# A change to a kernel

A Trainium2 kernel in Tile. Each change is traced through the code before it is run; then its result is given, and at the end why.

## The inputs

From the reference program:

~~~python
kernel_name = 'mk_cond_resid_d4_seqx_r4_9d0153'
~~~

The reference program's inputs, by name, type and shape:

~~~text
x: float32 [32, 64, 1024]
itok_B_78_3631: int32 [32]
itok_B_0_15: int32 [32]
itok_B_1_14: int32 [32]
itok_B_2_6: int32 [32]
L0_cond_log_dt: float32 [64]
L0_cond_C: float32 [64, 64, 2]
L0_cond_log_A_real: float32 [64, 64]
L0_cond_A_imag: float32 [64, 64]
L0_cond_D: float32 [64]
L1_cond_weight: float32 [16, 1024, 1024]
L2_cond_weight: float32 [16, 1024, 1024]
L3_cond_W_gate: float32 [2752, 1024]
L3_cond_W_up: float32 [2752, 1024]
L3_cond_W_down: float32 [1024, 2752]
L3_cond_A_gate: float32 [1, 16, 16, 1024]
L3_cond_B_gate: float32 [1, 16, 2752, 16]
L3_cond_A_up: float32 [1, 16, 16, 1024]
L3_cond_B_up: float32 [1, 16, 2752, 16]
L3_cond_A_down: float32 [1, 16, 16, 2752]
L3_cond_B_down: float32 [1, 16, 1024, 16]
~~~

## The kernel

This version passes the check below. Parts that the changes do not touch are left out, as marked.

~~~python
import math
from contextlib import ExitStack
import concourse.bass as bass
import concourse.tile as tile
from concourse import mybir
from concourse._compat import with_exitstack
F32 = mybir.dt.float32
F32R = mybir.dt.float32r
I32 = mybir.dt.int32
AF = mybir.ActivationFunctionType
ALU = mybir.AluOpType
SP = mybir.EngineType.SP
P = 128
B, H, L = 32, 64, 1024
NS = 64
KT = L // P
F = 2752
FT = F // P
TAIL = F - FT * P
R = 16
NE = 16
GB = 4
GT = GB * H
NG = B // GB
CHUNKS = (4, 8, 8, 8, 4)
TMAX = max(CHUNKS) * H
BLOCKS = (5, 4, 4, 4, 4)
NB = len(BLOCKS)
BMAX = max(BLOCKS)
FIRST = tuple(sum(BLOCKS[:k]) for k in range(NB))
ADW = BMAX * P
NQ = FT // 2 + 1
HG = 8
LQ = 32
KROW = P + L
TWO_PI = 2.0 * math.pi
MAGIC = 1.5 * 2.0**23
# ... lines 38 to 40 left out
LN2_HI = 0.693359375
LN2_LO = math.log(2.0) - LN2_HI
PI_IN = 3.1415925
CO_LVAL = 0
CO_PHI = CO_LVAL + 2 * LQ
CO_SGN = CO_PHI + 4
CO_POS = CO_SGN + 1
CO_GU = CO_POS + KT
CO_AD = CO_GU + 1
CO_BD = CO_AD + 1
CO_Q = CO_BD + 2
CO_K = CO_Q + NQ
CO_ID = CO_K + NB
CO_BM = CO_ID + P
CO_N = CO_BM + GT
@with_exitstack
def kernel_body(
    ctx: ExitStack,
    tc: tile.TileContext,
    consts: bass.AP,
    xt: bass.AP,
    xf: bass.AP,
    ssm: bass.AP,
    lens: bass.AP,
    ids: bass.AP,
    ids_lora: bass.AP,
# ... lines 67 to 76 left out
):
    nc = tc.nc
    starts = [sum(CHUNKS[:c]) for c in range(len(CHUNKS))]
    n_chunks = len(CHUNKS)
    cpool = ctx.enter_context(tc.tile_pool(name="cpool", bufs=1))
    xpool = ctx.enter_context(tc.tile_pool(name="xpool", bufs=2))
    wpool = ctx.enter_context(tc.tile_pool(name="wpool", bufs=W_BUFS))
    apool = ctx.enter_context(tc.tile_pool(name="apool", bufs=2))
    psum = ctx.enter_context(
        tc.tile_pool(name="psum", bufs=6, space=bass.MemoryType.PSUM)
    )
    psumy = ctx.enter_context(
        tc.tile_pool(name="psumy", bufs=1, space=bass.MemoryType.PSUM)
    )
    dram = ctx.enter_context(
        tc.tile_pool(name="dram", bufs=1, space=bass.MemoryType.DRAM)
    )
    def ps_tile(name):
        return psum.tile([P, 512], F32, tag="ps", name=name)
    cst = cpool.tile([P, CO_N], F32, tag="cst", name="cst")
    nc.sync.dma_start(cst, consts)
    ident = cst[:, CO_ID : CO_ID + P]
    bmask = cst[:, CO_BM : CO_BM + GT]
    def col(i):
        return cst[:, i : i + 1]
    ids_sb = cpool.tile([1, 2 * B], I32, tag="ids", name="ids_sb")
    nc.sync.dma_start(ids_sb, ids)
    il = cpool.tile([P, NG + n_chunks], I32, tag="il", name="il")
    nc.sync.dma_start(il, ids_lora)
    rows_gu = cpool.tile([P, NG], I32, tag="rgu", name="rows_gu")
    rows_bgu = cpool.tile([P, NG, NQ], I32, tag="rbgu", name="rows_bgu")
    rows_bd = cpool.tile([P, NG], I32, tag="rbd", name="rows_bd")
    rows_ad = cpool.tile([P, n_chunks, NB], I32, tag="rad", name="rows_ad")
    def lora_rows():
        gf = cpool.tile([P, NG], F32, tag="gf", name="gf")
        nc.vector.tensor_scalar(gf, il[:, :NG], float(R), col(CO_GU), ALU.mult, ALU.add)
        nc.vector.tensor_copy(rows_gu, gf)
        for g in range(NG):
            nc.vector.tensor_scalar(
                rows_bgu[:, g, :], cst[:, CO_Q : CO_Q + NQ], gf[:, g : g + 1], None, ALU.add
            )
        nc.vector.tensor_scalar(
            rows_bd, il[:, :NG], col(CO_BD), col(CO_BD + 1), ALU.mult, ALU.add
        )
        cf = cpool.tile([P, n_chunks], F32, tag="cf", name="cf")
        nc.vector.tensor_scalar(cf, il[:, NG:], float(R), col(CO_AD), ALU.mult, ALU.add)
        for c in range(n_chunks):
            nc.vector.tensor_scalar(
                rows_ad[:, c, :], cst[:, CO_K : CO_K + NB], cf[:, c : c + 1], None, ALU.add
            )
    xs = {}
    def x_tile(c):
        xs[c] = xpool.tile([P, KT, CHUNKS[c] * H], F32, tag="x", name=f"x{c}")
        return xs[c]
    def split(src, n, name):
        hi = wpool.tile([P, L], F32R, tag="hi", name=f"hi_{name}")
        lo = wpool.tile([P, L], F32R, tag="lo", name=f"lo_{name}")
        nc.scalar.copy(hi[:, :n], src)
        nc.vector.tensor_tensor(lo[:, :n], src, hi[:, :n], ALU.subtract)
        return hi, lo
    def load(src, n, name):
        raw = wpool.tile([P, L], F32, tag="raw", name=f"raw_{name}", bufs=RAW_BUFS)
        dst = raw[:, :n]
        if len(src.shape) == 3:
            dst = dst.rearrange("p (a b) -> p a b", a=src.shape[1])
        return raw, nc.sync.dma_start(dst, src)
    loads = []
    def adapter(w, layer, b):
        c = max(i for i in range(n_chunks) if starts[i] <= b)
        lo_col = (b - starts[c]) * H
        name = f"a{layer}_{b}"
        st = {}
        def begin():
            with ExitStack() as after:
                if len(loads) > 3:
                    after.enter_context(tc.issue_after(loads[-4]))
                st["e"] = nc.values_load(
                    ids_sb[0:1, layer * B + b : layer * B + b + 1],
                    engines=[SP],
                    min_val=0,
                    max_val=NE - 1,
                )
            cols = xs[c][:, :, lo_col : lo_col + H]
            hl = apool.tile([P, KT, 2, H], F32R, tag="hl", name=f"hl_{name}")
            nc.scalar.copy(hl[:, :, 0, :], cols)
            nc.vector.tensor_tensor(hl[:, :, 1, :], cols, hl[:, :, 0, :], ALU.subtract)
            st["hl"] = hl
            st["y"] = psumy.tile([P, L], F32, tag="y", name=f"y_{name}")
        def step(kt):
            if kt == 0:
                begin()
            raw, ld = load(
                w[bass.ds(st["e"], 1), :, kt * L : (kt + 1) * L].rearrange("e p f -> p (e f)"),
                L,
                f"{name}_{kt}",
            )
            if kt == KT - 1:
                loads.append(ld.ins)
            for part, wt in enumerate(split(raw, L, f"{name}_{kt}")):
                for o in range(2):
                    nc.tensor.matmul(
                        st["y"][:, o * 512 : (o + 1) * 512],
                        st["hl"][:, kt, :, :].rearrange("p s t -> p (s t)"),
                        wt[:, o * 512 : (o + 1) * 512],
                        start=(kt == 0 and part == 0),
                        stop=(kt == KT - 1 and part == 1),
                    )
            if kt == KT - 1:
                st["ysb"] = []
                for o in range(2):
                    ysb = apool.tile([P, 512], F32, tag="ysb", name=f"ysb_{name}_{o}", bufs=YSB_BUFS)
                    nc.scalar.copy(ysb, st["y"][:, o * 512 : (o + 1) * 512])
                    st["ysb"].append(ysb)
        def end():
            for o in range(2):
                ps = ps_tile(f"py_{name}_{o}")
                for i in range(4):
                    nc.tensor.transpose(
                        ps[:, i * P : (i + 1) * P],
                        st["ysb"][o][:, i * P : (i + 1) * P],
                        ident,
                    )
                pv = ps.rearrange("p (k s t) -> p k s t", k=4, s=2)
                cols = xs[c][:, 4 * o : 4 * o + 4, lo_col : lo_col + H]
                nc.vector.tensor_tensor(cols, pv[:, :, 0, :], cols, ALU.add)
                nc.vector.tensor_tensor(cols, pv[:, :, 1, :], cols, ALU.add)
        return [lambda kt=kt: step(kt) for kt in range(KT)], end
    def adapters(c):
        n = CHUNKS[c]
        order = []
        for i in range(n + 1):
            if i < n:
                order.append((w1, 0, starts[c] + i))
            if i > 0:
                order.append((w2, 1, starts[c] + i - 1))
        ready = None
        for w, layer, b in order:
            steps, end = adapter(w, layer, b)
            for i, s in enumerate(steps):
                s()
                if i == 1 and ready is not None:
                    ready()
                    ready = None
                yield
            if layer == 1 and b == starts[c] + n - 1:
                end()
            else:
                ready = end
    def ffn_pools():
        return ctx.enter_context(tc.tile_pool(name="fpool", bufs=1))
    def gather(table, index, width, tag, name, bufs):
        t = fpool.tile([P, width], F32, tag=tag, name=name, bufs=bufs)
        nc.gpsimd.indirect_dma_start(
            out=t,
            out_offset=None,
            in_=table,
            in_offset=bass.IndirectOffsetOnAxis(ap=index, axis=0),
        )
        return t
    def ffn(c):
        T = CHUNKS[c] * H
        G = T // GT
        g0 = starts[c] // GB
        x_c = xs[c]
        fhi = fpool.tile([P, KT, TMAX], F32R, tag="fhi", name=f"fhi_{c}")
        flo = fpool.tile([P, KT, TMAX], F32R, tag="flo", name=f"flo_{c}")
        for b in range(CHUNKS[c]):
            cols = slice(b * H, (b + 1) * H)
            nc.scalar.copy(fhi[:, :, cols], x_c[:, :, cols])
            nc.vector.tensor_tensor(
                flo[:, :, cols], x_c[:, :, cols], fhi[:, :, cols], ALU.subtract
            )
        def gcols(g):
            return slice(g * GT, (g + 1) * GT)
        lora = []
        for g in range(G):
            name = f"{c}_{g}"
            raw = gather(agu, rows_gu[:, g0 + g : g0 + g + 1], L, "gr", f"agu_{name}", 3)
            ahi = wpool.tile([P, L], F32R, tag="hi", name=f"aguh_{name}")
            alo = wpool.tile([P, L], F32R, tag="lo", name=f"agul_{name}")
            for q in range(0, KT, 4):
                ps = ps_tile(f"pa_{name}_{q}")
                for i in range(4):
                    nc.tensor.transpose(
# ... lines 261 to 277 left out
            tm = fpool.tile([P, GT], F32, tag="tm", name=f"tm_{name}")
            thi = fpool.tile([P, GT], F32R, tag=f"thi{g}", name=f"thi_{name}")
            tlo = fpool.tile([P, GT], F32R, tag=f"tlo{g}", name=f"tlo_{name}")
            tg = fpool.tile([P, GT], F32R, tag=f"tg{g}", name=f"tg_{name}")
            tu = fpool.tile([P, GT], F32R, tag=f"tu{g}", name=f"tu_{name}")
# ... lines 283 to 291 left out
        def bgu_piece(q):
            pieces = []
            for g in range(G):
# ... lines 295 to 298 left out
                sg = fpool.tile([P, 2 * P], F32R, tag=f"sg{g}", name=f"sg_{name}")
                su = fpool.tile([P, 2 * P], F32R, tag=f"su{g}", name=f"su_{name}")
# ... lines 301 to 305 left out
            return pieces
        def project(ps, hi, lo, n=P):
            for kt in range(KT):
                s = slice(kt * P, kt * P + n)
                for i, (wt, xx) in enumerate(((hi, fhi), (hi, flo), (lo, fhi))):
                    nc.tensor.matmul(
                        ps[:, :T],
                        wt[:, s],
                        xx[:, kt, :T],
                        start=(kt == 0 and i == 0),
                        stop=False,
                    )
        def lora_up(ps, g, pairs):
            for i, (wt, tt_) in enumerate(pairs):
                nc.tensor.matmul(
                    ps[:, gcols(g)], wt, tt_, start=False, stop=(g == G - 1 and i == len(pairs) - 1)
                )
        def down_rows(k):
            nj = BLOCKS[k] + (k == NB - 1)
            raw = gather(ad, rows_ad[:, c, k : k + 1], ADW, "gr", f"ad_{c}_{k}", 3)
            t = fpool.tile([P, BMAX, 2, 2, 64], F32R, tag="ads", name=f"ads_{c}_{k}")
# ... lines 327 to 345 left out
        acc = fpool.tile([P, TMAX], F32, tag="acc", name=f"acc_{c}")
        bts = bgu_piece(0)
        for k in range(NB):
            act = [
                fpool.tile([P, BMAX, TMAX], F32R, tag=f"act{i}", name=f"act{i}_{c}_{k}")
# ... lines 351 to 353 left out
            def gated(gate, up, n, ahi, alo, name):
                sg = fpool.tile([P, TMAX], F32, tag="sg", name=f"sgm_{name}", bufs=2)
                nc.scalar.activation(sg[:n, :T], gate, AF.Sigmoid)
                nc.vector.tensor_tensor(sg[:n, :T], sg[:n, :T], gate, ALU.mult)
                nc.vector.tensor_tensor(sg[:n, :T], sg[:n, :T], up, ALU.mult)
                nc.scalar.copy(ahi, sg[:n, :T])
                nc.vector.tensor_tensor(alo, sg[:n, :T], ahi, ALU.subtract)
# ... lines 361 to 391 left out
            if k == NB - 1:
# ... lines 393 to 397 left out
                for g in range(G):
                    thi, tlo, _, _ = lora[g]
                    sg, su = bts[g]
                    bh = fpool.tile([P, P], F32R, tag=f"bh{g}", name=f"bh_{c}_{g}")
                    bl = fpool.tile([P, P], F32R, tag=f"bl{g}", name=f"bl_{c}_{g}")
# ... lines 403 to 410 left out
                up = fpool.tile([P, TMAX], F32, tag="sg", name=f"upt_{c}", bufs=2)
# ... lines 412 to 440 left out
            if k == NB - 1:
                td = fpool.tile([P, TMAX], F32, tag="sg", name=f"td_{c}", bufs=2)
# ... lines 443 to 457 left out
            for ht in range(KT):
# ... lines 459 to 477 left out
                if k == NB - 1:
                    for g in range(G):
                        bh = fpool.tile(
                            [P, P], F32R, tag=f"bdh{g}", name=f"bdh_{c}_{ht}_{g}", bufs=2
                        )
                        bl = fpool.tile(
                            [P, P], F32R, tag=f"bdl{g}", name=f"bdl_{c}_{ht}_{g}", bufs=2
                        )
                        src = bdr[g][:, ht * P : (ht + 1) * P]
                        nc.scalar.copy(bh, src)
                        nc.vector.tensor_tensor(bl, src, bh, ALU.subtract)
                        lora_up(
                            ps,
# ... lines 491 to 495 left out
                        )
                nc.vector.tensor_tensor(x_c[:, ht, :], ps[:, :T], x_c[:, ht, :], ALU.add)
                if k == NB - 1:
                    nc.scalar.dma_start(
                        out[:, ht, starts[c] * H : starts[c] * H + T], x_c[:, ht, :]
                    )
                yield
    n_steps = 1 + 2 * FT + 1 + NB * KT
    spilled = convolution(tc, cst, xt, xf, ssm, lens, x_tile, ps_tile, dram, lora_rows, starts)
    for _ in adapters(0):
        pass
    fpool = ffn_pools()
    for c in range(n_chunks):
        other = iter(())
        n_other = 0
        if c + 1 < n_chunks:
            if c + 1 in spilled:
                nc.sync.dma_start(x_tile(c + 1), spilled[c + 1])
            other = adapters(c + 1)
            n_other = CHUNKS[c + 1] * 2 * KT
        done = 0
        for i, _ in enumerate(ffn(c)):
            want = min(n_other, (i + 1) * n_other // (n_steps - 2))
            while done < want:
                next(other)
                done += 1
        for _ in other:
            pass
RAW_BUFS = 6
W_BUFS = 5
YSB_BUFS = 2
def convolution(tc, cst, xt, xf, ssm, lens, x_tile, ps_tile, dram, lora_rows, starts):
    nc = tc.nc
    with ExitStack() as ctx:
        s1 = ctx.enter_context(tc.tile_pool(name="s1", bufs=1))
        s2 = ctx.enter_context(tc.tile_pool(name="s2", bufs=2))
        par = s1.tile([P, 6, H], F32, tag="par", name="par")
        nc.sync.dma_start(par, ssm)
        ln = s1.tile([P, B], I32, tag="len", name="ln")
        nc.sync.dma_start(ln, lens.partition_broadcast(P))
        aim, cre, cim, dskip = (par[:, i, :] for i in range(2, 6))
        n_small = [0]
        def small():
            n_small[0] += 1
            return s1.tile([P, H], F32, tag=f"sm{n_small[0]}", name=f"sm{n_small[0]}")
        def col(i):
            return cst[:, i : i + 1]
        def tt(o, a, b, op):
            nc.vector.tensor_tensor(o, a, b, op)
            return o
        def sine(theta, phi, turns, new):
            k, r = new("k"), new("r")
            nc.vector.tensor_scalar(k, theta, 1.0 / TWO_PI, turns, ALU.mult, ALU.add)
            nc.vector.tensor_scalar(k, k, MAGIC, MAGIC, ALU.add, ALU.subtract)
            nc.vector.scalar_tensor_tensor(r, k, -C1, theta, ALU.mult, ALU.add)
            nc.vector.scalar_tensor_tensor(r, k, -C2, r, ALU.mult, ALU.add)
            nc.vector.scalar_tensor_tensor(r, k, -C3, r, ALU.mult, ALU.add)
            nc.vector.tensor_scalar(r, r, phi, PI_IN, ALU.add, ALU.min)
            nc.vector.tensor_scalar(r, r, -PI_IN, None, ALU.max)
            s = new("s")
            nc.scalar.activation(s, r, AF.Sin)
            return s
        def exponential(v):
            n = v.shape[1]
            def new(name, dtype=F32):
                return s1.tile([P, n], dtype, tag=f"ex{name}", name=f"ex{name}")
            k, r, q, e = new("k"), new("r"), new("q"), new("e", I32)
            nc.vector.tensor_scalar(k, v, 1.0 / math.log(2.0), MAGIC, ALU.mult, ALU.add)
            nc.vector.tensor_scalar(k, k, MAGIC, -126.0, ALU.subtract, ALU.max)
            nc.vector.tensor_scalar(k, k, 127.0, None, ALU.min)
            nc.vector.scalar_tensor_tensor(r, k, -LN2_HI, v, ALU.mult, ALU.add)
            nc.vector.scalar_tensor_tensor(r, k, -LN2_LO, r, ALU.mult, ALU.add)
            nc.vector.tensor_scalar(q, r, 1.0 / math.factorial(8), None, ALU.mult)
            for i in range(7, 0, -1):
                nc.vector.scalar_tensor_tensor(
                    q, q, 1.0 / math.factorial(i), r, ALU.add, ALU.mult
                )
            nc.vector.tensor_scalar(e, k, 127.0, None, ALU.add)
            nc.vector.tensor_scalar(e, e, 23, None, ALU.logical_shift_left)
            nc.vector.scalar_tensor_tensor(
                k, q, 1.0, e.bitcast(F32), ALU.add, ALU.mult
            )
            return k
        x, y = small(), small()
        ex = exponential(par[:, 0:2, :].rearrange("p i h -> p (i h)"))
        dt, ea = ex[:, :H], ex[:, H:]
        nc.vector.scalar_tensor_tensor(x, ea, -1.0, dt, ALU.mult, ALU.mult)
        tt(y, aim, dt, ALU.mult)
        t, em, ep = small(), small(), small()
        nc.scalar.activation(t, x, AF.Tanh, scale=0.5)
        nc.vector.tensor_scalar(em, t, -1.0, 1.0, ALU.mult, ALU.add)
        nc.vector.reciprocal(em, em)
        nc.vector.scalar_tensor_tensor(em, t, 2.0, em, ALU.mult, ALU.mult)
        nc.vector.tensor_scalar(ep, em, 1.0, None, ALU.add)
        yh = small()
        nc.vector.tensor_scalar(yh, y, 0.5, None, ALU.mult)
        sh = sine(yh, 0.0, 0.0, lambda _: small())
        ch = sine(yh, math.pi / 2, 0.25, lambda _: small())
        zr, zi, u = small(), small(), small()
        nc.vector.scalar_tensor_tensor(u, ep, 2.0, sh, ALU.mult, ALU.mult)
        tt(zi, u, ch, ALU.mult)
        tt(u, u, sh, ALU.mult)
        tt(zr, em, u, ALU.subtract)
        nr, ni, v = small(), small(), small()
        tt(nr, zr, cre, ALU.mult)
        tt(v, zi, cim, ALU.mult)
        tt(nr, nr, v, ALU.subtract)
        tt(ni, zr, cim, ALU.mult)
        tt(v, zi, cre, ALU.mult)
        tt(ni, ni, v, ALU.add)
        den, w, ctr, cti = small(), small(), small(), small()
        tt(den, ea, ea, ALU.mult)
        tt(w, aim, aim, ALU.mult)
        tt(den, den, w, ALU.add)
        nc.vector.reciprocal(den, den)
        nc.vector.tensor_scalar(den, den, col(CO_SGN), None, ALU.mult)
        tt(ctr, ni, aim, ALU.mult)
        tt(w, nr, ea, ALU.mult)
        tt(ctr, ctr, w, ALU.subtract)
        tt(ctr, ctr, den, ALU.mult)
        tt(cti, ni, ea, ALU.mult)
        tt(w, nr, aim, ALU.mult)
        nc.vector.scalar_tensor_tensor(cti, cti, -1.0, w, ALU.mult, ALU.subtract)
        tt(cti, cti, den, ALU.mult)
        lnf = s1.tile([P, B], F32, tag="lnf", name="lnf")
        nc.vector.tensor_copy(lnf, ln)
        mask = s1.tile([P, KT, B], F32, tag="mask", name="mask")
        for kt in range(KT):
            nc.vector.tensor_scalar(
                mask[:, kt, :], lnf, col(CO_POS + kt), None, ALU.is_gt
            )
        maskf = mask.rearrange("p k b -> p (k b)")
        zero = s1.tile([HG, P], F32, tag="zero", name="zero")
        nc.vector.memset(zero, 0.0)
        xs = []
        for c, n in enumerate(CHUNKS):
            if c < 2:
                xs.append(x_tile(c))
            else:
                xs.append(s1.tile([P, KT, n * H], F32, tag=f"xc{c}", name=f"xc{c}"))
            nc.scalar.dma_start(xs[c], xt[:, :, starts[c] * H : (starts[c] + n) * H])
        def kernels(g):
            h0 = g * HG
            shape = [P, HG, LQ]
            def over_l(ap):
                return ap[:, h0 : h0 + HG].unsqueeze(2).to_broadcast(shape)
            def over_h(at):
                return cst[:, at : at + LQ].unsqueeze(1).to_broadcast(shape)
            n = [0]
            def big(tag):
                n[0] += 1
                return s1.tile(shape, F32, tag=f"b{tag}", name=f"b{tag}{g}_{n[0]}")
            def powers(at, tag):
                theta, rho = big(f"th{tag}"), big(f"rho{tag}")
                tt(theta, over_l(y), over_h(at), ALU.mult)
                tt(rho, over_l(x), over_h(at), ALU.mult)
                nc.scalar.activation(rho, rho, AF.Exp)
                return theta, rho
            th1, rho1 = powers(CO_LVAL, "1")
            th2, rho2 = powers(CO_LVAL + LQ, "2")
            def flat_sine(theta, i, tag):
                return sine(
                    theta.rearrange("p h l -> p (h l)"),
                    col(CO_PHI + i),
                    col(CO_PHI + 2 + i),
                    lambda q: big(q if q == "k" else f"{q}{tag}").rearrange("p h l -> p (h l)"),
                ).rearrange("p (h l) -> p h l", l=LQ)
            p1 = flat_sine(th1, 0, "p")
            q1 = flat_sine(th1, 1, "q")
            p2 = flat_sine(th2, 0, "e")
            gt = s2.tile(shape, F32, tag="gt", name=f"gt{g}")
            et = s2.tile(shape, F32, tag="et", name=f"et{g}")
            tt(et, p2, rho2, ALU.mult)
            tt(p1, p1, over_l(ctr), ALU.mult)
            tt(q1, q1, over_l(cti), ALU.mult)
            tt(p1, p1, q1, ALU.add)
            tt(gt, p1, rho1, ALU.mult)
            ps = ps_tile(f"pk{g}")
            for i in range(HG):
                nc.tensor.matmul(
                    ps[:LQ, i * LQ : (i + 1) * LQ],
                    gt[:, i, :],
                    et[:, i, :],
                    start=True,
                    stop=True,
                )
            ks = s2.tile([LQ, HG, LQ], F32, tag="ks", name=f"ks{g}")
            nc.vector.tensor_copy(ks.rearrange("a h b -> a (h b)"), ps[:LQ, : HG * LQ])
            k0 = ks[0:1, :, 0]
            tt(k0, k0, dskip[0:1, h0 : h0 + HG], ALU.add)
            kp = dram.tile([HG, KROW], F32, tag=f"kp{g}", name=f"kp{g}")
            nc.scalar.dma_start(kp[:, :P], zero)
            nc.scalar.dma_start(kp[:, P:].rearrange("h (a b) -> a h b", b=LQ), ks)
            return kp
        def convolve(g, kp):
            for h0 in range(0, HG, 4):
                ha = g * HG + h0
                uf = s2.tile([P, 4, KT, B], F32, tag="uf", name=f"uf{ha}")
                nc.sync.dma_start(uf, xf[:, ha : ha + 4])
                tmp = s2.tile([P, 4, KT * B], F32, tag="tmp", name=f"tmp{ha}", bufs=1)
                for i in range(0, 4, 2):
                    hk = s2.tile([P, 2, L], F32, tag="hk", name=f"hk{ha + i}")
                    nc.sync.dma_start(
                        hk,
                        bass.AP(
                            tensor=kp.tensor,
                            offset=kp[h0 + i : h0 + i + 1, 1:2].offset,
                            ap=[[1, P], [KROW, 2], [1, L]],
                        ),
                    )
                    ps = ps_tile(f"pc{ha + i}").rearrange("p (i t) -> p i t", i=2)
                    for j in range(2):
                        for d in range(KT):
                            nc.tensor.matmul(
                                ps[:, j, d * B :],
                                hk[:, j, d * P : (d + 1) * P],
                                uf[:, i + j, : KT - d, :].rearrange("p k b -> p (k b)"),
                                start=(d == 0),
                                stop=(d == KT - 1),
                            )
                    tt(
                        tmp[:, i : i + 2, :],
                        ps,
                        maskf.unsqueeze(1).to_broadcast([P, 2, KT * B]),
                        ALU.mult,
                    )
                tv = tmp.rearrange("p i (k b) -> p k b i", b=B)
                for c, n in enumerate(CHUNKS):
                    xv = xs[c].rearrange("p k (b h) -> p k b h", h=H)[:, :, :, ha : ha + 4]
                    bs = slice(starts[c], starts[c] + n)
                    tt(xv, xv, tv[:, :, bs, :], ALU.add)
        ready = kernels(0)
        for g in range(H // HG):
            nxt = kernels(g + 1) if g + 1 < H // HG else None
            convolve(g, ready)
            ready = nxt
        lora_rows()
        spilled = {}
        for c in range(2, len(CHUNKS)):
            t = dram.tile([P, KT, CHUNKS[c] * H], F32, tag=f"xd{c}", name=f"xd{c}")
            nc.scalar.dma_start(t, xs[c])
            spilled[c] = t
        return spilled
def _constants(np):
    p = np.arange(P)
    im = p >= NS
    c = np.zeros((P, CO_N), np.float32)
    c[:, CO_LVAL : CO_LVAL + LQ] = LQ * np.arange(LQ)
    c[:, CO_LVAL + LQ : CO_LVAL + 2 * LQ] = np.arange(LQ)
    for i, turns in enumerate((np.where(im, 0.0, 0.25), np.where(im, 0.25, 0.5))):
        c[:, CO_PHI + i] = TWO_PI * turns
        c[:, CO_PHI + 2 + i] = turns
    c[:, CO_SGN] = np.where(im, -2.0, 2.0)
    c[:, CO_POS : CO_POS + KT] = p[:, None] + P * np.arange(KT)
    c[:, CO_GU] = NE * R * (p // 64) + p % R
    c[:, CO_AD] = p % R
    c[:, CO_BD] = np.where(p < 64, 0, R)
    c[:, CO_BD + 1] = np.where(p < 64, NE * R + p, p % R)
    c[:, CO_Q : CO_Q + NQ] = 2 * NE * R * np.arange(NQ)
    c[:, CO_K : CO_K + NB] = NE * R * np.arange(NB)
    c[:, CO_ID : CO_ID + P] = np.eye(P)
    c[:, CO_BM : CO_BM + GT] = 0.5 * (p[:, None] % 64 // R == np.arange(GT) // H)
    return c
def _layouts(np, v):
    cont = np.ascontiguousarray
    def pad(a, axis, size):
        width = [(0, 0)] * a.ndim
        width[axis] = (0, size - a.shape[axis])
        return np.pad(a, width)
    x = v["x"].reshape(B, H, KT, P)
    xt = x.transpose(3, 2, 0, 1).reshape(P, KT, B * H)
    xf = x[..., ::-1].transpose(3, 1, 2, 0)
    def states(a):
        return np.concatenate([a.T, a.T])
    c = v["L0_cond_C"]
    ssm = np.stack(
        [
            np.broadcast_to(v["L0_cond_log_dt"], (P, H)),
            states(v["L0_cond_log_A_real"]),
            states(v["L0_cond_A_imag"]),
            states(c[..., 0]),
# ... lines 777 to 780 left out
    )
    def adapters(w):
        return w.transpose(0, 2, 1).reshape(NE, KT, P, L).transpose(0, 2, 1, 3).reshape(NE, P, KT * L)
    def hidden(w):
        n = w.shape[0] // P
        return w.reshape(n, P, KT, P).transpose(0, 3, 2, 1).reshape(n, P, L)
# ... lines 787 to 796 left out
    def b_rows(b):
        b = pad(b[0].transpose(0, 2, 1).reshape(NE * R, F), 1, NQ * 2 * P)
        return b.reshape(NE * R, NQ, 2 * P).transpose(1, 0, 2)
# ... lines 800 to 805 left out
    columns = [np.tile(np.repeat(lora[g * GB : (g + 1) * GB], R), 2) for g in range(NG)]
    at = 0
    for n in CHUNKS:
        columns.append(np.tile(np.repeat(lora[at : at + n], R), 8 // n))
# ... lines 810 to 829 left out
def kernel(**inputs):
# ... lines 831 to 835 left out
    args = [
        nc.dram_tensor(
# ... lines 838 to 841 left out
    out = nc.dram_tensor("out_y", (P, KT, B * H), F32, kind="ExternalOutput").ap()
# ... lines 843 to 851 left out
~~~

## The check

Each version is built for the chip and then run in the instruction-level simulator with its race detector on. The run must end, and the outputs must be finite and agree with the reference within bounds. A version can fail by a data race, a semaphore race, a deadlock, NaN or inf, wrong values, a read of memory that it has not written, or a refusal by the build. The simulator fills memory that was never written with NaN and refuses most reads of bytes that still belong to an earlier tile. Tile gives a tile its slot at its first write; tiles of one tag take their slots in the order in which the code first writes them, while other ready work may be reordered; a deadlock over slots is found when the kernel is built.

## Change 1, to the kernel above

~~~diff
--- before.py
+++ after.py
@@ -30,7 +30,6 @@
 FIRST = tuple(sum(BLOCKS[:k]) for k in range(NB))
 ADW = BMAX * P
 NQ = FT // 2 + 1
-HG = 8
 LQ = 32
 KROW = P + L
 TWO_PI = 2.0 * math.pi
@@ -93,8 +92,12 @@
     )
     def ps_tile(name):
         return psum.tile([P, 512], F32, tag="ps", name=name)
+    ahead = ExitStack()
+    before = ahead.enter_context(tc.tile_pool(name="before", bufs=1))
+    par = before.tile([P, 6, H], F32, tag="par", name="par")
+    nc.sync.dma_start(par, ssm)
     cst = cpool.tile([P, CO_N], F32, tag="cst", name="cst")
-    nc.sync.dma_start(cst, consts)
+    nc.scalar.dma_start(cst, consts)
     ident = cst[:, CO_ID : CO_ID + P]
     bmask = cst[:, CO_BM : CO_BM + GT]
     def col(i):
@@ -103,6 +106,8 @@
     nc.sync.dma_start(ids_sb, ids)
     il = cpool.tile([P, NG + n_chunks], I32, tag="il", name="il")
     nc.sync.dma_start(il, ids_lora)
+    ln = before.tile([P, B], I32, tag="len", name="ln")
+    nc.sync.dma_start(ln, lens.partition_broadcast(P))
     rows_gu = cpool.tile([P, NG], I32, tag="rgu", name="rows_gu")
     rows_bgu = cpool.tile([P, NG, NQ], I32, tag="rbgu", name="rows_bgu")
     rows_bd = cpool.tile([P, NG], I32, tag="rbd", name="rows_bd")
@@ -128,17 +133,33 @@
     def x_tile(c):
         xs[c] = xpool.tile([P, KT, CHUNKS[c] * H], F32, tag="x", name=f"x{c}")
         return xs[c]
+    early = {}
     def split(src, n, name):
-        hi = wpool.tile([P, L], F32R, tag="hi", name=f"hi_{name}")
-        lo = wpool.tile([P, L], F32R, tag="lo", name=f"lo_{name}")
+        first = early.get("pool")
+        if first is not None:
+            hi = first.tile([P, L], F32R, tag=f"hi_{name}", name=f"hi_{name}")
+            lo = src.bitcast(F32R)
+        else:
+            hi = wpool.tile([P, L], F32R, tag="hi", name=f"hi_{name}")
+            lo = wpool.tile([P, L], F32R, tag="lo", name=f"lo_{name}")
         nc.scalar.copy(hi[:, :n], src)
-        nc.vector.tensor_tensor(lo[:, :n], src, hi[:, :n], ALU.subtract)
+        with ExitStack() as after:
+            if early.get("after") is not None:
+                after.enter_context(tc.issue_after(early["after"]))
+            nc.vector.tensor_tensor(lo[:, :n], src, hi[:, :n], ALU.subtract)
         return hi, lo
     def load(src, n, name):
-        raw = wpool.tile([P, L], F32, tag="raw", name=f"raw_{name}", bufs=RAW_BUFS)
+        first = early.get("pool")
+        if first is not None:
+            raw = first.tile([P, L], F32, tag=f"raw_{name}", name=f"raw_{name}")
+        else:
+            raw = wpool.tile([P, L], F32, tag="raw", name=f"raw_{name}", bufs=RAW_BUFS)
         dst = raw[:, :n]
         if len(src.shape) == 3:
             dst = dst.rearrange("p (a b) -> p a b", a=src.shape[1])
+        elif len(src.shape) == 5:
+            _, a, b, c, d = src.shape
+            dst = dst.rearrange("p (a b c d) -> p a b c d", a=a, b=b, c=c, d=d)
         return raw, nc.sync.dma_start(dst, src)
     loads = []
     def adapter(w, layer, b):
@@ -222,6 +243,19 @@
                 end()
             else:
                 ready = end
+    def late_x(c):
+        n = CHUNKS[c]
+        x = x_tile(c)
+        nc.sync.dma_start(x, xt[:, :, starts[c] * H : (starts[c] + n) * H])
+        xv = x.rearrange("p k (b h) -> p b k h", h=H)
+        b0 = starts[c] - starts[2]
+        for q in range(0, H // 4, 4):
+            raw, _ = load(late[:, q : q + 4, b0 : b0 + n], 4 * n * KT * 4, f"y{c}_{q}")
+            rv = raw[:, : 4 * n * KT * 4].rearrange("p (g b k i) -> p g b k i", g=4, b=n, k=KT)
+            for g in range(4):
+                h = (q + g) * 4
+                cols = xv[:, :, :, h : h + 4]
+                nc.vector.tensor_tensor(cols, rv[:, g], cols, ALU.add)
     def ffn_pools():
         return ctx.enter_context(tc.tile_pool(name="fpool", bufs=1))
     def gather(table, index, width, tag, name, bufs):
@@ -501,16 +535,26 @@
                     )
                 yield
     n_steps = 1 + 2 * FT + 1 + NB * KT
-    spilled = convolution(tc, cst, xt, xf, ssm, lens, x_tile, ps_tile, dram, lora_rows, starts)
-    for _ in adapters(0):
-        pass
+    with ahead:
+        early["pool"] = before
+        late, last = convolution(
+            tc, cst, par, ln, xt, xf, x_tile, ps_tile, dram, starts
+        )
+        with tc.issue_after(last):
+            lora_rows()
+        early["after"] = last
+        for i, _ in enumerate(adapters(0)):
+            if i == N_EARLY - 1:
+                early["pool"] = None
+            elif i == N_EARLY + W_BUFS:
+                early["after"] = None
     fpool = ffn_pools()
     for c in range(n_chunks):
         other = iter(())
         n_other = 0
         if c + 1 < n_chunks:
-            if c + 1 in spilled:
-                nc.sync.dma_start(x_tile(c + 1), spilled[c + 1])
+            if c > 0:
+                late_x(c + 1)
             other = adapters(c + 1)
             n_other = CHUNKS[c + 1] * 2 * KT
         done = 0
@@ -524,16 +568,25 @@
 RAW_BUFS = 6
 W_BUFS = 5
 YSB_BUFS = 2
-def convolution(tc, cst, xt, xf, ssm, lens, x_tile, ps_tile, dram, lora_rows, starts):
+N_EARLY = 3
+GROUPS = (4, 8, 12, 12, 12, 16)
+HG = max(GROUPS)
+HK_BUFS = 3
+def convolution(tc, cst, par, ln, xt, xf, x_tile, ps_tile, dram, starts):
     nc = tc.nc
     with ExitStack() as ctx:
         s1 = ctx.enter_context(tc.tile_pool(name="s1", bufs=1))
         s2 = ctx.enter_context(tc.tile_pool(name="s2", bufs=2))
-        par = s1.tile([P, 6, H], F32, tag="par", name="par")
-        nc.sync.dma_start(par, ssm)
-        ln = s1.tile([P, B], I32, tag="len", name="ln")
-        nc.sync.dma_start(ln, lens.partition_broadcast(P))
         aim, cre, cim, dskip = (par[:, i, :] for i in range(2, 6))
+        n_groups = len(GROUPS)
+        firsts = [sum(GROUPS[:g]) for g in range(n_groups)]
+        made = {}
+        zero = s1.tile([HG, P], F32, tag="zero", name="zero")
+        nc.vector.memset(zero, 0.0)
+        kps = []
+        for g, n in enumerate(GROUPS):
+            kps.append(dram.tile([n, KROW], F32, tag=f"kp{g}", name=f"kp{g}"))
+            nc.scalar.dma_start(kps[g][:, :P], zero[:n])
         n_small = [0]
         def small():
             n_small[0] += 1
@@ -581,42 +634,44 @@
         dt, ea = ex[:, :H], ex[:, H:]
         nc.vector.scalar_tensor_tensor(x, ea, -1.0, dt, ALU.mult, ALU.mult)
         tt(y, aim, dt, ALU.mult)
-        t, em, ep = small(), small(), small()
-        nc.scalar.activation(t, x, AF.Tanh, scale=0.5)
-        nc.vector.tensor_scalar(em, t, -1.0, 1.0, ALU.mult, ALU.add)
-        nc.vector.reciprocal(em, em)
-        nc.vector.scalar_tensor_tensor(em, t, 2.0, em, ALU.mult, ALU.mult)
-        nc.vector.tensor_scalar(ep, em, 1.0, None, ALU.add)
-        yh = small()
-        nc.vector.tensor_scalar(yh, y, 0.5, None, ALU.mult)
-        sh = sine(yh, 0.0, 0.0, lambda _: small())
-        ch = sine(yh, math.pi / 2, 0.25, lambda _: small())
-        zr, zi, u = small(), small(), small()
-        nc.vector.scalar_tensor_tensor(u, ep, 2.0, sh, ALU.mult, ALU.mult)
-        tt(zi, u, ch, ALU.mult)
-        tt(u, u, sh, ALU.mult)
-        tt(zr, em, u, ALU.subtract)
-        nr, ni, v = small(), small(), small()
-        tt(nr, zr, cre, ALU.mult)
-        tt(v, zi, cim, ALU.mult)
-        tt(nr, nr, v, ALU.subtract)
-        tt(ni, zr, cim, ALU.mult)
-        tt(v, zi, cre, ALU.mult)
-        tt(ni, ni, v, ALU.add)
-        den, w, ctr, cti = small(), small(), small(), small()
-        tt(den, ea, ea, ALU.mult)
-        tt(w, aim, aim, ALU.mult)
-        tt(den, den, w, ALU.add)
-        nc.vector.reciprocal(den, den)
-        nc.vector.tensor_scalar(den, den, col(CO_SGN), None, ALU.mult)
-        tt(ctr, ni, aim, ALU.mult)
-        tt(w, nr, ea, ALU.mult)
-        tt(ctr, ctr, w, ALU.subtract)
-        tt(ctr, ctr, den, ALU.mult)
-        tt(cti, ni, ea, ALU.mult)
-        tt(w, nr, aim, ALU.mult)
-        nc.vector.scalar_tensor_tensor(cti, cti, -1.0, w, ALU.mult, ALU.subtract)
-        tt(cti, cti, den, ALU.mult)
+        ctr, cti = small(), small()
+        def states():
+            t, em, ep = small(), small(), small()
+            nc.scalar.activation(t, x, AF.Tanh, scale=0.5)
+            nc.vector.tensor_scalar(em, t, -1.0, 1.0, ALU.mult, ALU.add)
+            nc.vector.reciprocal(em, em)
+            nc.vector.scalar_tensor_tensor(em, t, 2.0, em, ALU.mult, ALU.mult)
+            nc.vector.tensor_scalar(ep, em, 1.0, None, ALU.add)
+            yh = small()
+            nc.vector.tensor_scalar(yh, y, 0.5, None, ALU.mult)
+            sh = sine(yh, 0.0, 0.0, lambda _: small())
+            ch = sine(yh, math.pi / 2, 0.25, lambda _: small())
+            zr, zi, u = small(), small(), small()
+            nc.vector.scalar_tensor_tensor(u, ep, 2.0, sh, ALU.mult, ALU.mult)
+            tt(zi, u, ch, ALU.mult)
+            tt(u, u, sh, ALU.mult)
+            tt(zr, em, u, ALU.subtract)
+            nr, ni, v = small(), small(), small()
+            tt(nr, zr, cre, ALU.mult)
+            tt(v, zi, cim, ALU.mult)
+            tt(nr, nr, v, ALU.subtract)
+            tt(ni, zr, cim, ALU.mult)
+            tt(v, zi, cre, ALU.mult)
+            tt(ni, ni, v, ALU.add)
+            den, w = small(), small()
+            tt(den, ea, ea, ALU.mult)
+            tt(w, aim, aim, ALU.mult)
+            tt(den, den, w, ALU.add)
+            nc.vector.reciprocal(den, den)
+            nc.vector.tensor_scalar(den, den, col(CO_SGN), None, ALU.mult)
+            tt(ctr, ni, aim, ALU.mult)
+            tt(w, nr, ea, ALU.mult)
+            tt(ctr, ctr, w, ALU.subtract)
+            tt(ctr, ctr, den, ALU.mult)
+            tt(cti, ni, ea, ALU.mult)
+            tt(w, nr, aim, ALU.mult)
+            nc.vector.scalar_tensor_tensor(cti, cti, -1.0, w, ALU.mult, ALU.subtract)
+            tt(cti, cti, den, ALU.mult)
         lnf = s1.tile([P, B], F32, tag="lnf", name="lnf")
         nc.vector.tensor_copy(lnf, ln)
         mask = s1.tile([P, KT, B], F32, tag="mask", name="mask")
@@ -624,54 +679,55 @@
             nc.vector.tensor_scalar(
                 mask[:, kt, :], lnf, col(CO_POS + kt), None, ALU.is_gt
             )
-        maskf = mask.rearrange("p k b -> p (k b)")
-        zero = s1.tile([HG, P], F32, tag="zero", name="zero")
-        nc.vector.memset(zero, 0.0)
+        n_here = starts[2]
+        n_late = B - n_here
         xs = []
-        for c, n in enumerate(CHUNKS):
-            if c < 2:
-                xs.append(x_tile(c))
-            else:
-                xs.append(s1.tile([P, KT, n * H], F32, tag=f"xc{c}", name=f"xc{c}"))
-            nc.scalar.dma_start(xs[c], xt[:, :, starts[c] * H : (starts[c] + n) * H])
+        for c in range(2):
+            xs.append(x_tile(c))
+            nc.scalar.dma_start(xs[c], xt[:, :, starts[c] * H : starts[c + 1] * H])
+        late = dram.tile([P, H // 4, n_late, KT, 4], F32, tag="late", name="late")
         def kernels(g):
-            h0 = g * HG
-            shape = [P, HG, LQ]
+            h0, n_h = firsts[g], GROUPS[g]
+            shape = [P, n_h, LQ]
             def over_l(ap):
-                return ap[:, h0 : h0 + HG].unsqueeze(2).to_broadcast(shape)
+                return ap[:, h0 : h0 + n_h].unsqueeze(2).to_broadcast(shape)
             def over_h(at):
                 return cst[:, at : at + LQ].unsqueeze(1).to_broadcast(shape)
             n = [0]
-            def big(tag):
+            def big(tag, pool=s1):
                 n[0] += 1
-                return s1.tile(shape, F32, tag=f"b{tag}", name=f"b{tag}{g}_{n[0]}")
-            def powers(at, tag):
-                theta, rho = big(f"th{tag}"), big(f"rho{tag}")
-                tt(theta, over_l(y), over_h(at), ALU.mult)
-                tt(rho, over_l(x), over_h(at), ALU.mult)
-                nc.scalar.activation(rho, rho, AF.Exp)
-                return theta, rho
-            th1, rho1 = powers(CO_LVAL, "1")
-            th2, rho2 = powers(CO_LVAL + LQ, "2")
+                t = pool.tile([P, HG, LQ], F32, tag=f"b{tag}", name=f"b{tag}{g}_{n[0]}")
+                return t[:, :n_h, :]
+            def product(a, at, tag):
+                t = big(tag)
+                tt(t, over_l(a), over_h(at), ALU.mult)
+                return t
+            rho1 = product(x, CO_LVAL, "rho1")
+            nc.scalar.activation(rho1, rho1, AF.Exp)
+            rho2 = product(x, CO_LVAL + LQ, "rho2")
+            nc.scalar.activation(rho2, rho2, AF.Exp)
+            yield
+            th1 = product(y, CO_LVAL, "th1")
+            th2 = product(y, CO_LVAL + LQ, "th2")
             def flat_sine(theta, i, tag):
                 return sine(
                     theta.rearrange("p h l -> p (h l)"),
                     col(CO_PHI + i),
                     col(CO_PHI + 2 + i),
-                    lambda q: big(q if q == "k" else f"{q}{tag}").rearrange("p h l -> p (h l)"),
+                    lambda q: big(q if q == "k" else f"r{tag}").rearrange("p h l -> p (h l)"),
                 ).rearrange("p (h l) -> p h l", l=LQ)
             p1 = flat_sine(th1, 0, "p")
             q1 = flat_sine(th1, 1, "q")
             p2 = flat_sine(th2, 0, "e")
-            gt = s2.tile(shape, F32, tag="gt", name=f"gt{g}")
-            et = s2.tile(shape, F32, tag="et", name=f"et{g}")
+            gt = big("gt")
+            et = big("et")
             tt(et, p2, rho2, ALU.mult)
             tt(p1, p1, over_l(ctr), ALU.mult)
             tt(q1, q1, over_l(cti), ALU.mult)
             tt(p1, p1, q1, ALU.add)
             tt(gt, p1, rho1, ALU.mult)
             ps = ps_tile(f"pk{g}")
-            for i in range(HG):
+            for i in range(n_h):
                 nc.tensor.matmul(
                     ps[:LQ, i * LQ : (i + 1) * LQ],
                     gt[:, i, :],
@@ -679,63 +735,70 @@
                     start=True,
                     stop=True,
                 )
-            ks = s2.tile([LQ, HG, LQ], F32, tag="ks", name=f"ks{g}")
-            nc.vector.tensor_copy(ks.rearrange("a h b -> a (h b)"), ps[:LQ, : HG * LQ])
+            ks = s1.tile([LQ, HG, LQ], F32, tag="ks", name=f"ks{g}")[:, :n_h, :]
+            made[g] = nc.vector.tensor_copy(
+                ks.rearrange("a h b -> a (h b)"), ps[:LQ, : n_h * LQ]
+            )
             k0 = ks[0:1, :, 0]
-            tt(k0, k0, dskip[0:1, h0 : h0 + HG], ALU.add)
-            kp = dram.tile([HG, KROW], F32, tag=f"kp{g}", name=f"kp{g}")
-            nc.scalar.dma_start(kp[:, :P], zero)
-            nc.scalar.dma_start(kp[:, P:].rearrange("h (a b) -> a h b", b=LQ), ks)
-            return kp
-        def convolve(g, kp):
-            for h0 in range(0, HG, 4):
-                ha = g * HG + h0
+            tt(k0, k0, dskip[0:1, h0 : h0 + n_h], ALU.add)
+            nc.scalar.dma_start(kps[g][:, P:].rearrange("h (a b) -> a h b", b=LQ), ks)
+        def convolve(g):
+            for h0 in range(0, GROUPS[g], 4):
+                ha = firsts[g] + h0
                 uf = s2.tile([P, 4, KT, B], F32, tag="uf", name=f"uf{ha}")
                 nc.sync.dma_start(uf, xf[:, ha : ha + 4])
-                tmp = s2.tile([P, 4, KT * B], F32, tag="tmp", name=f"tmp{ha}", bufs=1)
+                here = s2.tile([P, 4, KT, n_here], F32, tag="here", name=f"here{ha}")
+                there = s2.tile([P, n_late, KT, 4], F32, tag="there", name=f"there{ha}")
                 for i in range(0, 4, 2):
-                    hk = s2.tile([P, 2, L], F32, tag="hk", name=f"hk{ha + i}")
+                    hk = s2.tile([P, 2, L], F32, tag="hk", name=f"hk{ha + i}", bufs=HK_BUFS)
                     nc.sync.dma_start(
                         hk,
                         bass.AP(
-                            tensor=kp.tensor,
-                            offset=kp[h0 + i : h0 + i + 1, 1:2].offset,
+                            tensor=kps[g].tensor,
+                            offset=kps[g][h0 + i : h0 + i + 1, 1:2].offset,
                             ap=[[1, P], [KROW, 2], [1, L]],
                         ),
                     )
-                    ps = ps_tile(f"pc{ha + i}").rearrange("p (i t) -> p i t", i=2)
+                    ps = ps_tile(f"pc{ha + i}").rearrange("p (i k b) -> p i k b", i=2, b=B)
                     for j in range(2):
                         for d in range(KT):
                             nc.tensor.matmul(
-                                ps[:, j, d * B :],
+                                ps[:, j, d:, :].rearrange("p k b -> p (k b)"),
                                 hk[:, j, d * P : (d + 1) * P],
                                 uf[:, i + j, : KT - d, :].rearrange("p k b -> p (k b)"),
                                 start=(d == 0),
                                 stop=(d == KT - 1),
                             )
-                    tt(
-                        tmp[:, i : i + 2, :],
-                        ps,
-                        maskf.unsqueeze(1).to_broadcast([P, 2, KT * B]),
-                        ALU.mult,
-                    )
-                tv = tmp.rearrange("p i (k b) -> p k b i", b=B)
-                for c, n in enumerate(CHUNKS):
+                    for bs, dst in (
+                        (slice(0, n_here), here[:, i : i + 2]),
+                        (
+                            slice(n_here, B),
+                            there[:, :, :, i : i + 2].rearrange("p b k i -> p i k b"),
+                        ),
+                    ):
+                        n = bs.stop - bs.start
+                        tt(
+                            dst,
+                            ps[:, :, :, bs],
+                            mask[:, :, bs].unsqueeze(1).to_broadcast([P, 2, KT, n]),
+                            ALU.mult,
+                        )
+                nc.scalar.dma_start(late[:, ha // 4], there)
+                hv = here.rearrange("p i k b -> p k b i")
+                for c in range(2):
                     xv = xs[c].rearrange("p k (b h) -> p k b h", h=H)[:, :, :, ha : ha + 4]
-                    bs = slice(starts[c], starts[c] + n)
-                    tt(xv, xv, tv[:, :, bs, :], ALU.add)
-        ready = kernels(0)
-        for g in range(H // HG):
-            nxt = kernels(g + 1) if g + 1 < H // HG else None
-            convolve(g, ready)
-            ready = nxt
-        lora_rows()
-        spilled = {}
-        for c in range(2, len(CHUNKS)):
-            t = dram.tile([P, KT, CHUNKS[c] * H], F32, tag=f"xd{c}", name=f"xd{c}")
-            nc.scalar.dma_start(t, xs[c])
-            spilled[c] = t
-        return spilled
+                    tt(xv, xv, hv[:, :, starts[c] : starts[c + 1], :], ALU.add)
+        gens = [kernels(g) for g in range(n_groups)]
+        next(gens[0])
+        states()
+        for _ in gens[0]:
+            pass
+        for g in range(n_groups):
+            if g + 1 < n_groups:
+                for _ in gens[g + 1]:
+                    pass
+            convolve(g)
+        return late, made[n_groups - 1].ins
 def _constants(np):
     p = np.arange(P)
     im = p >= NS
~~~

### Trace

1. The diff, hunk by hunk.
 - `HG = 8` leaves the top; `GROUPS = (4, 8, 12, 12, 12, 16)`, `HG = max(GROUPS)` = 16, `N_EARLY = 3` and `HK_BUFS = 3` appear later.
 - A pool `before` (bufs=1) holds `par` and `ln`. The load of `cst` moves to the scalar queue.
 - `split` and `load` take tiles from `before` while `early["pool"]` is set, with `lo` in place over `raw`. `early["after"]` adds issue edges. `load` accepts a 5-D source.
 - `late_x` loads x from `xt` and adds pieces of the DRAM tile `late`.
 - The driver closes `before` after `adapters(0)`; `lora_rows` moves behind `last`.
 - `convolution` builds `kps` up front. `states()` holds the old parameter arithmetic. Chunks 2 to 4 no longer sit in SBUF.
 - `kernels(g)` becomes a generator with tiles of `[P, HG, LQ]`. The lambda for `flat_sine` changes its tags. `gt`, `et` and `ks` move to `s1`.
 - `convolve` writes `here` and `there`, stores `there` into `late`, and gives `hk` three slots.

2. Groups and shapes. The groups sum to 4+8+12+12+12+16 = 64 = H, and `firsts` is 0, 4, 12, 24, 36, 48. The last group's matmul outputs end at column 16*32 = 512, exactly one 2 KiB bank. PSUM holds six `ps` banks plus `y` of `[P, 1024]` fp32, two banks, so eight. This fits.

3. Does the space during the convolution still fit? Bytes per partition:
 - `cpool`: 1924+256+52+32+352+32+100+32+20 = 2800.
 - `xpool`: 2*16384 = 32768. `wpool`: 5*4096 + 5*4096 + 6*4096 = 65536. `apool`: 2*4096 + 2*2048 = 12288.
 - `before`: 1536 + 128 + three pairs of `raw` and `hi`, 24576, so 26240.
 - `s1`: `zero` 512, 22 small tiles 5632, four `ex` tiles 2048, `lnf` 128, `mask` 1024, `ks` 2048, and ten big tags of 2048 (rho1, rho2, th1, th2, k, rp, rq, re, gt, et) 20480. Sum 31872.
 - `s2`: `uf` 8192, `here` 2*1536 = 3072, `there` 2*2560 = 5120, `hk` 3*8192 = 24576. Sum 40960.
 The total is 212464. The Trainium skill's SBUF page gives about 208 KiB usable, so only about 370 bytes remain; rounding tiles to 32 bytes costs about 80. It fits narrowly, and only because the big tags number ten.

4. Which tags does `flat_sine` use? `sine` calls `k, r = new("k"), new("r")` and later `s = new("s")`. The new lambda is `big(q if q == "k" else f"r{tag}")`. For the first call, tag "p": `k` gets `bk`, `r` gets `brp`, and `s` also gets `brp`. Before the change, `f"{q}{tag}"` gave `brp` and `bsp`, two tags. `big` draws from `pool=s1`, opened with `bufs=1`, so `brp` has one slot.

5. Is the sharing harmless because `r` is dead when `s` is written? By hand for g = 0:
 - `nc.vector.scalar_tensor_tensor(r, k, -C1, theta, ...)` is the first write of `r`; it takes the only `brp` slot.
 - The next vector lines rewrite `r` through the two clamps.
 - `nc.scalar.activation(s, r, AF.Sin)` reads `r` and is the first write of `s`. It needs a `brp` slot.
 - The release of `r` depends on all accessors of `r`, and the last accessor is this same activation.
 The activation therefore needs a slot that comes free only after the activation has run. No reordering helps: its own input holds the slot that its output needs. Distinct names and the slice `t[:, :n_h, :]` do not change the tag.

6. Does an in-place form save it? An in-place write would name one tile on both sides, as `nc.scalar.activation(rho1, rho1, AF.Exp)` does. Here `s` comes from a second `pool.tile` call, so it is a separate tile with its own slot request. The `states()` calls escape, since `lambda _: small()` gives a new tag every time. The shared `bk` is also sound: the last reader of the first `k` is the C3 step writing `r`, and the next `k` is first written by a later instruction.

7. Early tiles. `adapters(0)` steps 0, 1 and 2 run with `early["pool"]` set, and after i = 2 it becomes None. Tags such as `raw_a0_0_0` are unique. `lo = src.bitcast(F32R)` is written by the subtract after `hi` has read `src`, with the dependence tracked. `before` closes inside `with ahead`, after `s1` and `s2` and ahead of `fpool`.

8. Could `issue_after(last)` form a second cycle? `last` is the vector copy of the last `ks`, traced earlier than the edges that point at it. It needs nothing from the adapters or `lora_rows`. Steps 3 to 8 make six `hi`/`lo` pairs on five slots; their subtracts follow `last`, and the matmuls then release slots in order. No cycle arises here.

9. Is every byte of `late` written before `late_x` reads it? `convolve` stores `late[:, ha // 4]` for ha = 0, 4, …, 60, all sixteen indices. `there` gets columns 0:2 and 2:4 from its two trips, over 20 batches, all KT. `late_x` reads q = 0, 4, 8, 12 with b0 = 0, 8 and 16; for n = 4 the last slice ends at 20. The raw width is 4*8*8*4 = 1024 for n = 8, within L. Tile tracks the DRAM tile's write-before-read dependence.

10. Kernel padding and parameters. `zero` is set before the `kps` stores, and `zero[:n]` stays within 16 rows. `next(gens[0])` stops after `rho1` and `rho2`, which need only `x`; `states()` then writes `ctr` and `cti` before the rest of group 0 reads them. The later generators run whole. `mask` slices and the split destinations cover batches 0:12 and 12:32.

11. Weighing. The space sum and the `late` traffic close. The `brp` cycle is met in the first group's first sine, on every schedule, and step 6 leaves no way round it. The expected outcome is that the scheduler finds no slot for `s` and the build reports a deadlock, ahead of any simulated data.

Verdict before the run: it deadlocks (chance of passing: 9 in 100).

### Result

The version deadlocked.

~~~text
DeadlockException: Deadlock detected!
Tile uf8_504 (needed by I-505, InstDMACopy from kernel.py::749) is waiting for a slot of tag 'uf' of pool 's2' (bufs=2); all of that tag's slots are held by uf0_339, uf4_455.
Tile brho11_1_276 (needed by I-277, InstTensorTensor from kernel.py::597) is waiting for a slot of tag 'brho1' of pool 's1' (bufs=1); all of that tag's slots are held by brho10_1_154.
Tile brho21_2_279 (needed by I-280, InstTensorTensor from kernel.py::597) is waiting for a slot of tag 'brho2' of pool 's1' (bufs=1); all of that tag's slots are held by brho20_2_157.
Tile bth12_3_394 (needed by I-395, InstTensorTensor from kernel.py::597) is waiting for a slot of tag 'bth1' of pool 's1' (bufs=1); all of that tag's slots are held by bth11_3_282.
Tile bth22_4_396 (needed by I-397, InstTensorTensor from kernel.py::597) is waiting for a slot of tag 'bth2' of pool 's1' (bufs=1); all of that tag's slots are held by bth21_4_284.
Tile bk1_8_297 (needed by I-299, InstTensorScalarPtr from kernel.py::601) is waiting for a slot of tag 'bk' of pool 's1' (bufs=1); all of that tag's slots are held by bk1_5_286.
Tile brp0_7_236 (needed by I-237, InstActivation from kernel.py::609) is waiting for a slot of tag 'brp' of pool 's1' (bufs=1); all of that tag's slots are held by brp0_6_228.
Tile brq0_10_247 (needed by I-248, InstActivation from kernel.py::609) is waiting for a slot of tag 'brq' of pool 's1' (bufs=1); all of that tag's slots are held by brq0_9_239.
Tile bre0_13_258 (needed by I-259, InstActivation from kernel.py::609) is waiting for a slot of tag 'bre' of pool 's1' (bufs=1); all of that tag's slots are held by bre0_12_250.
Tile raw_a0_1_1_1535 (needed by I-1536, InstDMACopy from kernel.py::163) is waiting for a slot of tag 'raw' of pool 'wpool' (bufs=6); all of that tag's slots are held by raw_a0_0_3_1457, raw_a0_0_4_1467, raw_a0_0_5_1477, raw_a0_0_6_1487, raw_a0_0_7_1497, raw_a0_1_0_1525.
[cut]
~~~

## Trying a fix

Steps 4 and 5 found it: I-237, an InstActivation, wants `brp0_7_236` while `brp0_6_228` holds `brp`; the `brq` and `bre` lines repeat it at I-248 and I-259. Writing the sine over `r` removes the second slot request; separate `s` tags would exceed step 3's margin.

~~~diff
--- before.py
+++ after.py
@@ -606,7 +606,6 @@
             nc.vector.tensor_scalar(r, r, phi, PI_IN, ALU.add, ALU.min)
             nc.vector.tensor_scalar(r, r, -PI_IN, None, ALU.max)
-            s = new("s")
-            nc.scalar.activation(s, r, AF.Sin)
-            return s
+            nc.scalar.activation(r, r, AF.Sin)
+            return r
         def exponential(v):
             n = v.shape[1]
~~~

The activation now reads and writes one tile, the form that `rho1` already uses, so `brp`, `brq` and `bre` each need one slot per group. `p1`, `q1` and `p2` are last read before the next group's sines need them. Two calls inside `states()` drop a small tile each, so step 3's total falls by 512 bytes to 211952. The remaining risk is a fault that the build never reached, in the early adapter tiles or the `late` traffic. Chance of passing: 83 in 100.

The patched version was refused by the build.

~~~text
DOES NOT COMPILE: [INTERNAL_ERROR] [NCC_INLA001] Unhandled exception with message: === BIR verification failed ===
Reason: Instruction output is consumed by FP32r matmult I-1417 but is not rounded to FP32r
Instruction: I-1411
Opcode: DMACopy
Instruction Source: (DMACopy: I-1411)Source Kernel "kernel:"File "kernel.py",line 163
Output index: 0
Argument AP:
Access Pattern: [[1024,128],[1,1024]]
Offset: 0
Memory Location: {raw_a0_0_0_1410}@SB<0,131648>(128x4096)#Internal DebugInfo: <raw_a0_0_0_1410||[128, 1024]>
[cut]
~~~

### A second try, on top of the first

The first fault is gone: the deadlock no longer appears, and the build reaches a check that it hid. The message, cut at its end, refuses FP32r matmul I-1417 because DMACopy I-1411 (line 163) writes `raw_a0_0_0_1410` unrounded. That tile is F32 and filled by `load`. The added `lo = src.bitcast(F32R)` makes the subtract write its F32R result into the same memory, and the matmul then reads it there, so the load counts as an unrounded producer although the subtract comes later. Step 7 checked only the dependence. The early steps 0 to 2 share this line. `lo` needs a location that only the subtract writes. Three new 4096-byte tiles in `before` would not fit; the existing `lo` tag of `wpool` costs nothing and leaves the early loads.

~~~diff
--- before.py
+++ after.py
@@ -139,5 +139,5 @@
         if first is not None:
             hi = first.tile([P, L], F32R, tag=f"hi_{name}", name=f"hi_{name}")
-            lo = src.bitcast(F32R)
+            lo = wpool.tile([P, L], F32R, tag="lo", name=f"lo_{name}")
         else:
             hi = wpool.tile([P, L], F32R, tag="hi", name=f"hi_{name}")
~~~

Every FP32r operand of an adapter now comes from a copy or subtract with F32R output, in a tile that no load writes. The space total is unchanged. The new risk is slots: steps 0 to 4 hold all five `lo` slots, and step 5 waits for step 0's matmuls. Those need `x0` and the subtract after `last`, and the convolution needs nothing from the adapters, so no cycle closes. Values and races have not yet been simulated, which leaves some doubt. Chance of passing: 82 in 100.

The patched version passed the check.

The pass confirms that the `lo` tile clears the refusal with the in-place sine kept; the patched version was not run on a chip. The patch cures both faults. It gives up the in-place `lo` of the first three steps, which now share five slots with later steps, so step 5's subtract waits for step 0's matmuls. No other place needs mending. The change's other hunks passed together, none tested alone.

## Why change 1 failed

Two rules decide the case. A slot is taken at a tile's first write and comes free only after all its accessors; the first half is stated in the check, the second is how the deadlock message reads. Before the change, `f"{q}{tag}"` kept `r` and `s` in separate tags.

The second rule comes from the build's refusal: a tile that an FP32r matmul reads may not also be filled by a load from a kernel input that does not round to FP32r, and a later rounding write does not excuse the load. By the printed code the subtract rewrites all of `lo` before the matmuls read it, so this is a rule of the build; no run shown computed wrong values from the shared tile. Before the change, `lo` had its own F32R tile in `wpool`, written by the subtract alone.

On a chip. The build stops while the instructions are being ordered, so no program exists and nothing reaches a chip.

The trace in hindsight. Steps 4 to 6 decided the first failure. The message confirms it for all three sines.

Step 3's numbers recount. The `small()` calls are x, y, ctr, cti, then t, em, ep, then yh, two times k, r, s, then zr, zi, u, then nr, ni, v, then den, w: 4+3+1+6+3+3+2 = 22 tiles of 256 bytes, 5632; the sum 212464 also stands.

Step 7 stopped short. The dependence it names is real, but it did not ask whether the build lets an FP32r matmul read an F32R view of a tile that a load fills. The first try's run shows that it does not.

The deadlock alone left the data flow of steps 8 to 10 unsettled. The patched version passed with the same pools, two small tiles fewer, and the same `late` traffic and issue edges, which speaks for those steps.

To carry over. When a change merges tile tags, check each instruction that first writes one tile of the tag while reading others of it. If those hold all the slots of the tag, and with `bufs=1` a single one does, it waits for a slot that its own input holds; writing in place, one more slot or a separate tag avoids that. When a change writes in place through an F32R view, check every writer of that tile: an FP32r matmul's operand may not share the tile with an unrounded load from a kernel input.
